# Moving the late x3 write-backs to DRAM (groups 5 to 7) from the sync queue to the scalar queue

A Trainium2 kernel in raw Bass, reviewed for correctness before it was run.

## The reference

~~~python
import numpy as np
import jax
import jax.numpy as jnp
def _softmax(x, axis=-1):
    return jax.nn.softmax(x, axis=axis)
def _gelu(x):
    return jax.nn.gelu(x, approximate=True)
def _silu(x):
    return jax.nn.silu(x)
def _sigmoid(x):
    return jax.nn.sigmoid(x)
def _layernorm(x, axis=-1, eps=1e-05):
    m = jnp.mean(x, axis=axis, keepdims=True)
    v = jnp.var(x, axis=axis, keepdims=True)
    return (x - m) / jnp.sqrt(v + eps)
def _scatter_add(tgt, idx, src, axis=0):
    return tgt.at[idx].add(src)
def _segment_sum(src, seg, n):
    return jax.ops.segment_sum(src, seg, n)
kernel_name = 'mk_conv_seq_d1_conv_nchw256_r4_8e952e'
def setup_inputs(seed: int=0):
    np.random.seed(seed)
    _w = jnp.asarray
    def _rec_inputs():
        import jax
        import jax.numpy as jnp
        _gk = jax.random.key(seed)
        x = -0.000125 + 0.9999 * jax.random.normal(jax.random.fold_in(_gk, 1), (32, 64, 16, 16), jnp.float32)
        return x
    x = _rec_inputs()
    def _L0_conv_setup():
        import jax, jax.numpy as jnp
        from jax import lax
        import numpy as np
        WR = 7
        NH = 4
        FF = 3.0
        def _conv_bn(x, w, s, b, groups=1):
            y = lax.conv_general_dilated(x, w, (1, 1), 'SAME', dimension_numbers=('NCHW', 'OIHW', 'NCHW'), feature_group_count=groups)
            return y * s[None, :, None, None] + b[None, :, None, None]
        def _ffn(x, w1, s1, b1, w2, s2, b2):
            return _conv_bn(jax.nn.relu(_conv_bn(x, w1, s1, b1)), w2, s2, b2)
        def _focus(t):
            n0 = jnp.linalg.norm(t, axis=-1, keepdims=True)
            tp = t ** FF
            return tp / jnp.linalg.norm(tp, axis=-1, keepdims=True) * n0
        def _attn(xw, wq, wkv, pos, scale_p, dwc_w, dwc_b, proj_w, proj_b):
            Bw, N, C = xw.shape
            hd = C // NH
            q = xw @ wq.T
            kv = xw @ wkv.T
            k, v = (kv[..., :C], kv[..., C:])
            k = k + pos
            sc = jax.nn.softplus(scale_p)
            q = (jax.nn.relu(q) + 1e-06) / sc
            k = (jax.nn.relu(k) + 1e-06) / sc
            q, k = (_focus(q), _focus(k))
            heads = lambda t: t.reshape(Bw, N, NH, hd).transpose(0, 2, 1, 3).reshape(Bw * NH, N, hd)
            q, k, v = (heads(q), heads(k), heads(v))
            z = 1.0 / (jnp.einsum('bic,bc->bi', q, k.sum(axis=1)) + 1e-06)
            if N * N * (hd + hd) > hd * hd * (N + N):
                kv2 = jnp.einsum('bjc,bjd->bcd', k, v)
                y = jnp.einsum('bic,bcd,bi->bid', q, kv2, z)
            else:
                qk = jnp.einsum('bic,bjc->bij', q, k)
                y = jnp.einsum('bij,bjd,bi->bid', qk, v, z)
            num = int(round(N ** 0.5))
            fm = v.reshape(-1, num, num, hd).transpose(0, 3, 1, 2)
            fm = lax.conv_general_dilated(fm, dwc_w, (1, 1), 'SAME', dimension_numbers=('NCHW', 'OIHW', 'NCHW'), feature_group_count=hd)
            fm = fm + dwc_b[None, :, None, None]
            y = y + fm.transpose(0, 2, 3, 1).reshape(-1, N, hd)
            y = y.reshape(Bw, NH, N, hd).transpose(0, 2, 1, 3).reshape(Bw, N, C)
            return y @ proj_w.T + proj_b
        def _windowed_attn(x, wq, wkv, pos, scale_p, dwc_w, dwc_b, proj_w, proj_b):
            B, C, H, W = x.shape
            xh = x.transpose(0, 2, 3, 1)
            pb, pr = (-H % WR, -W % WR)
            xh = jnp.pad(xh, ((0, 0), (0, pb), (0, pr), (0, 0)))
            pH, pW = (H + pb, W + pr)
            nH, nW = (pH // WR, pW // WR)
            xw = xh.reshape(B, nH, WR, nW, WR, C).transpose(0, 1, 3, 2, 4, 5)
            xw = xw.reshape(B * nH * nW, WR * WR, C)
            xw = _attn(xw, wq, wkv, pos, scale_p, dwc_w, dwc_b, proj_w, proj_b)
            xh = xw.reshape(B, nH, nW, WR, WR, C).transpose(0, 1, 3, 2, 4, 5).reshape(B, pH, pW, C)
            return xh[:, :H, :W].transpose(0, 3, 1, 2)
        def _forward(x, dw0_w, dw0_s, dw0_b, f0_w1, f0_s1, f0_b1, f0_w2, f0_s2, f0_b2, wq, wkv, pos, scale_p, dwc_w, dwc_b, proj_w, proj_b, dw1_w, dw1_s, dw1_b, f1_w1, f1_s1, f1_b1, f1_w2, f1_s2, f1_b2):
            C = x.shape[1]
            x = x + _conv_bn(x, dw0_w, dw0_s, dw0_b, groups=C)
            x = x + _ffn(x, f0_w1, f0_s1, f0_b1, f0_w2, f0_s2, f0_b2)
            x = x + _windowed_attn(x, wq, wkv, pos, scale_p, dwc_w, dwc_b, proj_w, proj_b)
            x = x + _conv_bn(x, dw1_w, dw1_s, dw1_b, groups=C)
            x = x + _ffn(x, f1_w1, f1_s1, f1_b1, f1_w2, f1_s2, f1_b2)
            return x
        key = jax.random.key(seed)
        ks = iter(jax.random.split(key, 32))
        rn = lambda shape, s=0.02: jax.random.normal(next(ks), shape, jnp.float32) * s
        C, H, B = (64, 16, 32)
        hid, hd = (2 * C, C // NH)
        d = {'x': jax.random.normal(next(ks), (B, C, H, H), jnp.float32)}
        d.update(dw0_w=rn((C, 1, 3, 3)), dw0_s=jnp.ones(C), dw0_b=jnp.zeros(C))
        d.update(f0_w1=rn((hid, C, 1, 1)), f0_s1=jnp.ones(hid), f0_b1=jnp.zeros(hid), f0_w2=rn((C, hid, 1, 1)), f0_s2=jnp.ones(C), f0_b2=jnp.zeros(C))
        d.update(wq=rn((C, C)), wkv=rn((2 * C, C)), pos=rn((1, WR * WR, C)), scale_p=rn((1, 1, C)), dwc_w=rn((hd, 1, 5, 5)), dwc_b=jnp.zeros(hd), proj_w=rn((C, C)), proj_b=jnp.zeros(C))
        d.update(dw1_w=rn((C, 1, 3, 3)), dw1_s=jnp.ones(C), dw1_b=jnp.zeros(C))
        d.update(f1_w1=rn((hid, C, 1, 1)), f1_s1=jnp.ones(hid), f1_b1=jnp.zeros(hid), f1_w2=rn((C, hid, 1, 1)), f1_s2=jnp.ones(C), f1_b2=jnp.zeros(C))
        return d
    _L0_conv_all = _L0_conv_setup()
    _L0_conv_in = {k: v for k, v in _L0_conv_all.items() if k in ('dw0_w', 'dw0_s', 'dw0_b', 'f0_w1', 'f0_s1', 'f0_b1', 'f0_w2', 'f0_s2', 'f0_b2', 'wq', 'wkv', 'pos', 'scale_p', 'dwc_w', 'dwc_b', 'proj_w', 'proj_b', 'dw1_w', 'dw1_s', 'dw1_b', 'f1_w1', 'f1_s1', 'f1_b1', 'f1_w2', 'f1_s2', 'f1_b2')}
    del _L0_conv_all
    return {'x': x, 'L0_conv_dw0_w': _L0_conv_in['dw0_w'], 'L0_conv_dw0_s': _L0_conv_in['dw0_s'], 'L0_conv_dw0_b': _L0_conv_in['dw0_b'], 'L0_conv_f0_w1': _L0_conv_in['f0_w1'], 'L0_conv_f0_s1': _L0_conv_in['f0_s1'], 'L0_conv_f0_b1': _L0_conv_in['f0_b1'], 'L0_conv_f0_w2': _L0_conv_in['f0_w2'], 'L0_conv_f0_s2': _L0_conv_in['f0_s2'], 'L0_conv_f0_b2': _L0_conv_in['f0_b2'], 'L0_conv_wq': _L0_conv_in['wq'], 'L0_conv_wkv': _L0_conv_in['wkv'], 'L0_conv_pos': _L0_conv_in['pos'], 'L0_conv_scale_p': _L0_conv_in['scale_p'], 'L0_conv_dwc_w': _L0_conv_in['dwc_w'], 'L0_conv_dwc_b': _L0_conv_in['dwc_b'], 'L0_conv_proj_w': _L0_conv_in['proj_w'], 'L0_conv_proj_b': _L0_conv_in['proj_b'], 'L0_conv_dw1_w': _L0_conv_in['dw1_w'], 'L0_conv_dw1_s': _L0_conv_in['dw1_s'], 'L0_conv_dw1_b': _L0_conv_in['dw1_b'], 'L0_conv_f1_w1': _L0_conv_in['f1_w1'], 'L0_conv_f1_s1': _L0_conv_in['f1_s1'], 'L0_conv_f1_b1': _L0_conv_in['f1_b1'], 'L0_conv_f1_w2': _L0_conv_in['f1_w2'], 'L0_conv_f1_s2': _L0_conv_in['f1_s2'], 'L0_conv_f1_b2': _L0_conv_in['f1_b2']}
def reference(x, L0_conv_dw0_w, L0_conv_dw0_s, L0_conv_dw0_b, L0_conv_f0_w1, L0_conv_f0_s1, L0_conv_f0_b1, L0_conv_f0_w2, L0_conv_f0_s2, L0_conv_f0_b2, L0_conv_wq, L0_conv_wkv, L0_conv_pos, L0_conv_scale_p, L0_conv_dwc_w, L0_conv_dwc_b, L0_conv_proj_w, L0_conv_proj_b, L0_conv_dw1_w, L0_conv_dw1_s, L0_conv_dw1_b, L0_conv_f1_w1, L0_conv_f1_s1, L0_conv_f1_b1, L0_conv_f1_w2, L0_conv_f1_s2, L0_conv_f1_b2):
    import jax
    import jax.numpy as jnp
    def _L0_conv_ref(x, dw0_w, dw0_s, dw0_b, f0_w1, f0_s1, f0_b1, f0_w2, f0_s2, f0_b2, wq, wkv, pos, scale_p, dwc_w, dwc_b, proj_w, proj_b, dw1_w, dw1_s, dw1_b, f1_w1, f1_s1, f1_b1, f1_w2, f1_s2, f1_b2):
        import jax, jax.numpy as jnp
        from jax import lax
        import numpy as np
        WR = 7
        NH = 4
        FF = 3.0
        def _conv_bn(x, w, s, b, groups=1):
            y = lax.conv_general_dilated(x, w, (1, 1), 'SAME', dimension_numbers=('NCHW', 'OIHW', 'NCHW'), feature_group_count=groups)
            return y * s[None, :, None, None] + b[None, :, None, None]
        def _ffn(x, w1, s1, b1, w2, s2, b2):
            return _conv_bn(jax.nn.relu(_conv_bn(x, w1, s1, b1)), w2, s2, b2)
        def _focus(t):
            n0 = jnp.linalg.norm(t, axis=-1, keepdims=True)
            tp = t ** FF
            return tp / jnp.linalg.norm(tp, axis=-1, keepdims=True) * n0
        def _attn(xw, wq, wkv, pos, scale_p, dwc_w, dwc_b, proj_w, proj_b):
            Bw, N, C = xw.shape
            hd = C // NH
            q = xw @ wq.T
            kv = xw @ wkv.T
            k, v = (kv[..., :C], kv[..., C:])
            k = k + pos
            sc = jax.nn.softplus(scale_p)
            q = (jax.nn.relu(q) + 1e-06) / sc
            k = (jax.nn.relu(k) + 1e-06) / sc
            q, k = (_focus(q), _focus(k))
            heads = lambda t: t.reshape(Bw, N, NH, hd).transpose(0, 2, 1, 3).reshape(Bw * NH, N, hd)
            q, k, v = (heads(q), heads(k), heads(v))
            z = 1.0 / (jnp.einsum('bic,bc->bi', q, k.sum(axis=1)) + 1e-06)
            if N * N * (hd + hd) > hd * hd * (N + N):
                kv2 = jnp.einsum('bjc,bjd->bcd', k, v)
                y = jnp.einsum('bic,bcd,bi->bid', q, kv2, z)
            else:
                qk = jnp.einsum('bic,bjc->bij', q, k)
                y = jnp.einsum('bij,bjd,bi->bid', qk, v, z)
            num = int(round(N ** 0.5))
            fm = v.reshape(-1, num, num, hd).transpose(0, 3, 1, 2)
            fm = lax.conv_general_dilated(fm, dwc_w, (1, 1), 'SAME', dimension_numbers=('NCHW', 'OIHW', 'NCHW'), feature_group_count=hd)
            fm = fm + dwc_b[None, :, None, None]
            y = y + fm.transpose(0, 2, 3, 1).reshape(-1, N, hd)
            y = y.reshape(Bw, NH, N, hd).transpose(0, 2, 1, 3).reshape(Bw, N, C)
            return y @ proj_w.T + proj_b
        def _windowed_attn(x, wq, wkv, pos, scale_p, dwc_w, dwc_b, proj_w, proj_b):
            B, C, H, W = x.shape
            xh = x.transpose(0, 2, 3, 1)
            pb, pr = (-H % WR, -W % WR)
            xh = jnp.pad(xh, ((0, 0), (0, pb), (0, pr), (0, 0)))
            pH, pW = (H + pb, W + pr)
            nH, nW = (pH // WR, pW // WR)
            xw = xh.reshape(B, nH, WR, nW, WR, C).transpose(0, 1, 3, 2, 4, 5)
            xw = xw.reshape(B * nH * nW, WR * WR, C)
            xw = _attn(xw, wq, wkv, pos, scale_p, dwc_w, dwc_b, proj_w, proj_b)
            xh = xw.reshape(B, nH, nW, WR, WR, C).transpose(0, 1, 3, 2, 4, 5).reshape(B, pH, pW, C)
            return xh[:, :H, :W].transpose(0, 3, 1, 2)
        def _forward(x, dw0_w, dw0_s, dw0_b, f0_w1, f0_s1, f0_b1, f0_w2, f0_s2, f0_b2, wq, wkv, pos, scale_p, dwc_w, dwc_b, proj_w, proj_b, dw1_w, dw1_s, dw1_b, f1_w1, f1_s1, f1_b1, f1_w2, f1_s2, f1_b2):
            C = x.shape[1]
            x = x + _conv_bn(x, dw0_w, dw0_s, dw0_b, groups=C)
            x = x + _ffn(x, f0_w1, f0_s1, f0_b1, f0_w2, f0_s2, f0_b2)
            x = x + _windowed_attn(x, wq, wkv, pos, scale_p, dwc_w, dwc_b, proj_w, proj_b)
            x = x + _conv_bn(x, dw1_w, dw1_s, dw1_b, groups=C)
            x = x + _ffn(x, f1_w1, f1_s1, f1_b1, f1_w2, f1_s2, f1_b2)
            return x
        return _forward(x, dw0_w, dw0_s, dw0_b, f0_w1, f0_s1, f0_b1, f0_w2, f0_s2, f0_b2, wq, wkv, pos, scale_p, dwc_w, dwc_b, proj_w, proj_b, dw1_w, dw1_s, dw1_b, f1_w1, f1_s1, f1_b1, f1_w2, f1_s2, f1_b2)
    def _gn(v, G=32, eps=1e-05):
        B_, C_, H_, W_ = v.shape
        g = v.reshape(B_, G, C_ // G, H_, W_)
        m = jnp.mean(g, axis=(2, 3, 4), keepdims=True)
        s = jnp.var(g, axis=(2, 3, 4), keepdims=True)
        return ((g - m) / jnp.sqrt(s + eps)).reshape(v.shape)
    def _ln_c(v, eps=1e-06):
        m = jnp.mean(v, axis=1, keepdims=True)
        s = jnp.var(v, axis=1, keepdims=True)
        return (v - m) / jnp.sqrt(s + eps)
    def _ln_t(v, eps=1e-05):
        m = jnp.mean(v, axis=-1, keepdims=True)
        s = jnp.var(v, axis=-1, keepdims=True)
        return (v - m) / jnp.sqrt(s + eps)
    def _to_tokens(v):
        B_, C_, H_, W_ = v.shape
        return v.reshape(B_, C_, H_ * W_).transpose(0, 2, 1)
    def _from_tokens(t, like):
        B_, C_, H_, W_ = like.shape
        return t.transpose(0, 2, 1).reshape(B_, C_, H_, W_)
    x = _L0_conv_ref(x, L0_conv_dw0_w, L0_conv_dw0_s, L0_conv_dw0_b, L0_conv_f0_w1, L0_conv_f0_s1, L0_conv_f0_b1, L0_conv_f0_w2, L0_conv_f0_s2, L0_conv_f0_b2, L0_conv_wq, L0_conv_wkv, L0_conv_pos, L0_conv_scale_p, L0_conv_dwc_w, L0_conv_dwc_b, L0_conv_proj_w, L0_conv_proj_b, L0_conv_dw1_w, L0_conv_dw1_s, L0_conv_dw1_b, L0_conv_f1_w1, L0_conv_f1_s1, L0_conv_f1_b1, L0_conv_f1_w2, L0_conv_f1_s2, L0_conv_f1_b2)
    return x
_drawn_inputs = setup_inputs
def setup_inputs(seed=0):
    import zlib
    import numpy as np
    out = dict(_drawn_inputs(seed))
    spreads = {'L0_conv_dw0_s': (1.0, 0.6),
     'L0_conv_dw0_b': (0.0, 0.1),
     'L0_conv_f0_s1': (1.0, 0.6),
     'L0_conv_f0_b1': (0.0, 0.457),
     'L0_conv_f0_s2': (1.0, 0.6),
     'L0_conv_f0_b2': (0.0, 0.1),
     'L0_conv_dwc_b': (0.0, 0.535),
     'L0_conv_proj_b': (0.0, 0.1),
     'L0_conv_dw1_s': (1.0, 0.6),
     'L0_conv_dw1_b': (0.0, 0.1),
     'L0_conv_f1_s1': (1.0, 0.6),
     'L0_conv_f1_b1': (0.0, 0.531),
     'L0_conv_f1_s2': (1.0, 0.6),
     'L0_conv_f1_b2': (0.0, 0.1)}
    factors = {'L0_conv_wq': 8.0,
     'L0_conv_wkv': 6.137,
     'L0_conv_pos': 8.0,
     'L0_conv_scale_p': 8.0,
     'L0_conv_dwc_w': 8.0,
     'L0_conv_proj_w': 3.438}
    for name, (base, spread) in spreads.items():
        noise = np.random.default_rng([zlib.crc32(name.encode()), seed]).standard_normal(out[name].shape)
        drawn = base * np.exp(spread * noise) if base else spread * noise
        out[name] = jnp.asarray(drawn.astype(out[name].dtype))
    for name, factor in factors.items():
        out[name] = (out[name] * factor).astype(out[name].dtype)
    return out
~~~

## The kernel before

This version passed the check below.

Parts that the change does not touch are left out, as marked.

~~~python
from contextlib import ExitStack
import numpy as np
import concourse.bass as bass
from concourse import mybir
F32 = mybir.dt.float32
ALU = mybir.AluOpType
ACT = mybir.ActivationFunctionType
AX_X = mybir.AxisListType.X
B, C, HW, HID = 32, 64, 16, 128
NH, HD, WR = 4, 16, 7
PX = HW * HW
NG = 8
GP = 2
GC = GP * PX
TOK = WR * HW
NT = 5
NS = 2 * NT
TC = 2 * C
GAP = PX + HW
RING = 3
TILES = 4
EPS = 1e-6
CONSTS = [("ident", 128), ("mask_band", 128), ("mask_bot", 128), ("head_mask", NH),
          ("win_band", 3), ("win_bot", 6), ("pad_sum", 128)]
FIRST = [("eye3", 32), ("dw0w", 6), ("dw0s", 2), ("dw0b", 1), ("dw1w", 6), ("dw1s", 2), ("dw1b", 1),
         ("f0b1", 1), ("f0b2", 1), ("f1b1", 1), ("f1b2", 1), ("dwcb", 1), ("projb", 1), ("scale", C), ("pos", C), ("mid", 3), ("mids", 1)]
WEIGHTS = [("w1_0", 128), ("f0s1", 128), ("w2_0", C), ("f0s2", C), ("wqk", 128), ("wv", C),
           ("postok", 2 * C), ("proj", 128), ("w1_1", 128), ("f1s1", 128), ("w2_1", C), ("f1s2", C)]
def columns(table):
    at, out = 0, {}
    for name, n in table:
        out[name] = (at, at + n)
        at += n
    return out, at
CCOL, CTOT = columns(CONSTS)
FCOL, FTOT = columns(FIRST)
WCOL, WTOT = columns(WEIGHTS)
def shape_constants():
    c = np.zeros((128, CTOT), np.float32)
    def put(name):
        a, b = CCOL[name]
        return c[:, a:b]
    put("ident")[:] = np.eye(128)
    tok = np.arange(128)
    band_ok = tok < TOK
    wx = np.minimum(tok % HW // WR, 2)
    n_band = tok // HW * WR + tok % HW - WR * wx
    pair, low = tok // 64, tok % 64
    bot_ok = low >= 32
    n_bot = (low // HW - 2) * WR + tok % HW - WR * wx
    same = wx[:, None] == wx[None]
    put("mask_band")[:] = same & band_ok[:, None] & band_ok[None]
    put("mask_bot")[:] = same & bot_ok[:, None] & bot_ok[None] & (pair[:, None] == pair[None])
    put("head_mask")[:] = (tok[:, None] % C // HD) == np.arange(NH)[None]
    put("win_band")[:] = (wx[:, None] == np.arange(3)[None]) & band_ok[:, None]
    for j in range(2):
        put("win_bot")[:, 3 * j:3 * j + 3] = (wx[:, None] == np.arange(3)[None]) & (bot_ok & (pair == j))[:, None]
    n = np.arange(WR * WR)
    right, below = n % WR >= 2, n // WR >= 2
    for row, padding in ((TOK, right), (0, below), (1, right | below)):
        put("pad_sum")[0:WR * WR, row] = padding
    put("mask_band")[TOK] = band_ok & (wx == 2)
    put("mask_bot")[0] = bot_ok & (wx < 2)
    put("mask_bot")[1] = bot_ok & (wx == 2)
    return c, [np.where(ok, n_of, 0) for n_of, ok in ((n_band, band_ok), (n_bot, bot_ok))]
def window_matrix(w):
    t = np.zeros((TOK, HD, TOK), w.dtype)
    for y_out in range(WR):
        for x_out in range(HW):
            for dy in range(5):
                for dx in range(5):
                    y_in, x_in = y_out + dy - 2, x_out + dx - 2
                    if 0 <= y_in < WR and 0 <= x_in < HW and min(x_in // WR, 2) == min(x_out // WR, 2):
                        t[y_in * HW + x_in, :, y_out * HW + x_out] = w[:, 0, dy, dx]
    return t
class Count:
    def __init__(self, sem):
        self.sem, self.n = sem, 0
    def mark(self, ins):
        ins.then_inc(self.sem, 1)
        self.n += 1
        return self.n
def window_block_kernel(nc, x, first, weights, consts, matrix, x3_out, out):
    x_v = x.rearrange("(g i) (e c) h w -> g c (i e) (h w)", i=2 * GP, e=2)
    out_v = out.rearrange("(g j a) c h w -> g (a c) j (h w)", j=GP, a=2)
    with ExitStack() as ctx:
        def sb(name, *shape, dt=F32):
            return ctx.enter_context(nc.sbuf_tensor(name, list(shape), dt))
        def sem(name):
            return ctx.enter_context(nc.semaphore(name))
        ps = ctx.enter_context(nc.psum_tensor("ps", [128, 8 * 512], F32))
        def bank(k, n=1):
            return ps[:, 512 * k:512 * (k + n)]
        P_DW, P_H, P_QK, P_V = 0, 1, 3, 6
        cst = sb("cst", 128, CTOT)
        wts = sb("wts", 128, WTOT)
        fst = sb("fst", 128, FTOT)
        def cc(name, p=128):
            a, b = CCOL[name]
            return cst[0:p, a:b]
        def ww(name, p=128):
            a, b = WCOL[name]
            return wts[0:p, a:b]
        def ff(name, p=128):
            a, b = FCOL[name]
            return fst[0:p, a:b]
        ident = cc("ident")
        xr = sb("xr", 96, RING, 2 * TILES, GAP)
        x3 = sb("x3", 128, 3, GP, GAP)
        part = sb("part", 128, 2, GC)
        mid = sb("mid", 128, 3)
        x1 = sb("x1", 128, 2, GC)
        hid = sb("hid", 128, 2, 2, GC)
        x2 = sb("x2", 128, NG, GC)
        dwr = sb("dwr", 96, 2, 2, 3)
        dwst = sb("dwst", 96, 2, 2, 3, 32)
        w1t = sb("w1t", 128, 2, 128)
        w2t = sb("w2t", 128, 2, C)
        wqk = sb("wqk_bd", 128, 4, C)
        projc = sb("projc", 128, 1)
        sp = sb("sp", 128, 8, C)
        inv = sb("inv", 128, C)
        etile = sb("etile", 128, C)
        pose = sb("pose", 128, NS, C)
        kpad = sb("kpad", 49, 6, C)
        kpn = sb("kpn", 49, 4)
        tqk = sb("tqk", 128, 2, NS, TC)
        kraw = sb("kraw", 128, NS, C)
        sq = sb("sq", 128, NS, TC)
        t3 = sb("t3", 128, 2, NS, TC)
        s6 = sb("s6", 128, NS, TC)
        nrm = sb("nrm", 128, 4, 20)
        foc = sb("foc", 128, 2, 20)
        kf = sb("kf", 128, NS, C)
        vband = sb("vband", 128, NG, 8, C)
        vbot = sb("vbot", 128, NG, 2, C)
        vmb = sb("vmb", 128, 3, 8, C)
        vmt = sb("vmt", 128, 6, 2, C)
        kv = sb("kv", 128, 18, C)
        den = sb("den", 128, 5, 40)
        q2 = sb("q2", 128, NS, C)
        qt = sb("qt", 128, GP, PX)
        y = sb("y", 128, NG, GC)
        tband = sb("tband", TOK, HD, TOK)
        tbot = sb("tbot", 128, HD, 32)
        fmband = sb("fmband", TOK, NG * 8, C)
        fmbot = sb("fmbot", 128, NG * 2, C)
        f_in, w1_in, w2_in, c_in, t_in = sem("f_in"), sem("w1_in"), sem("w2_in"), sem("c_in"), sem("t_in")
        xr_in = [sem(f"xr_in{k}") for k in range(RING)]
        zeroed, xr_zero = sem("zeroed"), sem("xr_zero")
        x3_ready, dw_ps, x1_ready = sem("x3_ready"), sem("dw_ps"), sem("x1_ready")
        h_ps, h_ready, f_ps, res_ready = sem("h_ps"), sem("h_ready"), sem("f_ps"), sem("res_ready")
        qk_ps, v_ps, tq_ready, kraw_ready, tk_ready = sem("qk_ps"), sem("v_ps"), sem("tq_ready"), sem("kraw_ready"), sem("tk_ready")
        sq_ready, t3_ready, s6_ready = sem("sq_ready"), sem("t3_ready"), sem("s6_ready")
        ratio_ready, foc_ready, kf_ready = sem("ratio_ready"), sem("foc_ready"), sem("kf_ready")
        v_ready, vm_ready = sem("v_ready"), sem("vm_ready")
        kv_ps, kv_ready, ks_ps, prod_ready, q2_ready = sem("kv_ps"), sem("kv_ready"), sem("ks_ps"), sem("prod_ready"), sem("q2_ready")
        qt_ps, qt_ready, y_ps, y_ready = sem("qt_ps"), sem("qt_ready"), sem("y_ps"), sem("y_ready")
        fm_ps, fm_ready = sem("fm_ps"), sem("fm_ready")
        tp_ps, ysum_ready, pj_ps = sem("tp_ps"), sem("ysum_ready"), sem("pj_ps")
        stored = sem("stored")
        exp_ready, ln_ready, pad_root, warmed = sem("exp_ready"), sem("ln_ready"), sem("pad_root"), sem("warmed")
        pads_ps, projc_read = sem("pads_ps"), sem("projc_read")
        abs_ready, u_ready, taps_ready, ffn_ready = sem("abs_ready"), sem("u_ready"), sem("taps_ready"), sem("ffn_ready")
        qk_ready, pad_ratio, pads_focused = sem("qk_ready"), sem("pad_ratio"), sem("pads_focused")
        x3_stored = sem("x3_stored")
        dve_step, pads_taken = sem("dve_step"), sem("pads_taken")
        FM_SLOTS = {4: [0, 1, 2, 3, 4], 8: [5, 6, 7, 8, 9]}
        FM_BANK = [1, 2, 1, 2, 1, 1, 2, 1, 2, 1]
        FM_PARTS = [2, 0, 1, 3, 4, 0, 2, 3, 1, 4]
        LAST = NG + 1
        AHEAD = 2
        FM_FIRST = 5
        TAPPED = 12
        DW_BANK = [0, 7] + [0] * 10 + [5, 6, 7, 0]
        def chunk(c):
            return c // 5, FM_PARTS[c]
        def chunks_before(n):
            return sum(len(chunks) for slot, chunks in FM_SLOTS.items() if slot < n)
        def dw_bank(m):
            return bank(DW_BANK[m])
        def turn_bank(g):
            return bank(1 if g < NG - 1 else 3)
        def project_bank(g):
            return bank(2 if g < NG - 1 else 4)
        def loads(m):
            return 48 * len(range(m % RING, m + 1, RING))
        block = ctx.enter_context(nc.Block())
        def taps_of(m, tile, dx):
            v = xr[:, m % RING, :, 0:PX]
            v = v.rearrange("p (j t) n -> p t j n", j=GP) if m < NG else v.rearrange("p (t j) n -> p t j n", j=GP)
            v = v[:, tile].rearrange("p j (h w) -> p j h w", w=HW)
            return v[:, :, :, max(dx, 0):HW + min(dx, 0)]
        @block.sync
        def _(eng):
            eng.dma_start(fst[:, :], first).then_inc(f_in, 16)
            def load(m):
                if m >= RING:
                    eng.wait_ge(dw_ps, m - RING + 1)
                at = xr[:, m % RING, :, :]
                eng.dma_start(at[32:64, :, 0:PX], x_v[m]).then_inc(xr_in[m % RING], 16)
                eng.dma_start(at[0:32, :, HW:PX], x_v[m][:, :, 0:PX - HW]).then_inc(xr_in[m % RING], 16)
                eng.dma_start(at[64:96, :, 0:PX - HW], x_v[m][:, :, HW:PX]).then_inc(xr_in[m % RING], 16)
            def bounce(g):
                eng.wait_ge(x3_ready, g + 1)
                eng.dma_start(x3_out[g], x3[:, g % 3, :, :].rearrange("p j n -> p (j n)")).then_inc(x3_stored, 16)
            def spread(g):
                m = NG + g
                eng.wait_ge(x3_stored, 16 * (g + 1))
                eng.wait_ge(dw_ps, m - RING + 1)
                at = xr[:, m % RING, :, :].rearrange("p (t j) n -> p t (j n)", j=GP)
                n = GP * GAP
                src = x3_out[g].rearrange("(t c) n -> c t n", c=32)
                eng.dma_start(at[32:64], src).then_inc(xr_in[m % RING], 16)
                eng.dma_start(at[0:32, :, HW:n], src[:, :, 0:n - HW]).then_inc(xr_in[m % RING], 16)
                eng.dma_start(at[64:96, :, 0:n - HW], src[:, :, HW:n]).then_inc(xr_in[m % RING], 16)
            def store(g):
                eng.wait_ge(res_ready, NG + g + 1)
                eng.dma_start(out_v[g], y[:, g, :].rearrange("p (j n) -> p j n", j=GP)).then_inc(stored, 16)
            half = WCOL["f0s2"][1]
            load(0)
            eng.dma_start(wts[:, 0:half], weights[:, 0:half]).then_inc(w1_in, 16)
            load(1)
            eng.dma_start(wts[:, half:WTOT], weights[:, half:WTOT]).then_inc(w2_in, 16)
            for m in range(2, NG):
                load(m)
            for g in range(NG):
                bounce(g)
                spread(g)
                if 1 <= g < 4:
                    store(g - 1)
            for g in range(3, NG):
                store(g)
            eng.wait_ge(stored, 16 * NG)
        @block.gpsimd
        def _(eng):
            eng.memset(x3[:, :, :, PX:GAP], 0.0).then_inc(zeroed, 1)
            eng.memset(wqk[:, :, :], 0.0).then_inc(zeroed, 1)
            eng.wait_ge(c_in, 16)
            def mask_band(g):
                eng.wait_ge(v_ready, 2 * (g + 1))
                if g >= 1:
                    eng.wait_ge(kv_ps, g)
                for w in range(3):
                    last = eng.tensor_scalar(vmb[:, w, :, :], vband[:, g, :, :], cc("win_band")[:, w:w + 1], 0.0,
                                             ALU.mult, ALU.add)
                last.then_inc(vm_ready, 1)
            def mask_bot(g):
                eng.wait_ge(v_ready, 2 * (g + 1))
                if g >= 1:
                    eng.wait_ge(kv_ps, g)
                for w in range(6):
                    last = eng.tensor_scalar(vmt[:, w, :, :], vbot[:, g, :, :], cc("win_bot")[:, w:w + 1], 0.0,
                                             ALU.mult, ALU.add)
                last.then_inc(vm_ready, 1)
            for g in range(NG):
                mask_bot(g)
                mask_band(g)
        @block.scalar
        def _(eng):
            def widened(m):
                s = m // NG
                eng.wait_ge(dw_ps, m + 1)
                if m >= 2:
                    eng.wait_ge(res_ready, m - 1)
                eng.activation(x1[:, m % 2, :], dw_bank(m), ACT.Identity, bias=ff(f"dw{s}b")).then_inc(x1_ready, 1)
            def hidden(m):
                s = m // NG
                for a in range(2):
                    eng.wait_ge(h_ps, 2 * m + a + 1)
                    if m >= 2 and a == 0:
                        eng.wait_ge(f_ps, m - 1)
                    eng.activation(hid[:, m % 2, a, :], bank(P_H + a), ACT.Relu,
                                   bias=ff(f"f{s}b1")).then_inc(h_ready, 1)
            def take_v(g):
                eng.wait_ge(v_ps, g + 1)
                src = ps[:, 512 * P_V:512 * P_V + 1024].rearrange("p (a n) -> p a n", a=2)
                eng.activation(vband[:, g, :, :].rearrange("p (t a) c -> p a t c", a=2),
                               src[:, :, 0:4 * C].rearrange("p a (t c) -> p a t c", c=C), ACT.Copy).then_inc(v_ready, 1)
                eng.activation(vbot[:, g, :, :], src[:, :, 4 * C:5 * C], ACT.Copy).then_inc(v_ready, 1)
            def squares(g):
                eng.wait_ge(tq_ready, g + 1)
                eng.wait_ge(tk_ready, g + 1)
                if g >= 1:
                    eng.wait_ge(ratio_ready, g)
                eng.activation(sq[:, :, :], tqk[:, g % 2, :, :], ACT.Square).then_inc(sq_ready, 1)
            def sixth(g):
                eng.wait_ge(t3_ready, g + 1)
                if g >= 1:
                    eng.wait_ge(ratio_ready, g)
                eng.activation(s6[:, :, :], t3[:, g % 2, :, :], ACT.Square).then_inc(s6_ready, 1)
            def ratio(g):
                eng.wait_ge(ratio_ready, g + 1)
                eng.activation(foc[:, g % 2, :], nrm[:, 3, :], ACT.Sqrt).then_inc(foc_ready, 1)
            def take_qt(g):
                eng.wait_ge(qt_ps, g + 1)
                eng.activation(qt[:, :, :], bank(P_V).rearrange("p (j n) -> p j n", j=GP), ACT.Copy).then_inc(qt_ready, 1)
            def take_kv(g):
                eng.wait_ge(kv_ps, g + 1)
                if g >= 1:
                    eng.wait_ge(y_ps, g)
                src = ps[:, 512 * P_QK:512 * P_QK + 1536].rearrange("p (k n) -> p k n", k=3)[:, :, 0:384]
                for h in range(NH):
                    last = eng.activation(kv[:, :, :].rearrange("p (k s) c -> p k (s c)", k=3)[:, :, h:384:NH],
                                          src[:, :, h:384:NH], ACT.Copy, scale=cc("head_mask")[:, h:h + 1])
                last.then_inc(kv_ready, 1)
            def take_y(g):
                eng.wait_ge(y_ps, g + 1)
                eng.activation(y[:, g, :], bank(P_V + 1), ACT.Copy).then_inc(y_ready, 1)
            def take_fm(c):
                eng.wait_ge(fm_ps, c + 1)
                half, part = chunk(c)
                if part < 4:
                    src = bank(FM_BANK[c])[0:TOK].rearrange("p (d s h) -> p s d h", d=4, h=NH)
                    dst = fmband[:, 32 * half:32 * half + 32, 16 * part:16 * part + 16]
                else:
                    src = bank(FM_BANK[c]).rearrange("p (d s h) -> p s d h", d=HD, h=NH)
                    dst = fmbot[:, 8 * half:8 * half + 8, :]
                eng.activation(dst.rearrange("p s (d h) -> p s d h", h=NH), src, ACT.Copy).then_inc(fm_ready, 1)
            eng.wait_ge(f_in, 16)
            eng.wait_ge(abs_ready, 1)
            eng.activation(sp[:, 1, :], sp[:, 0, :], ACT.Exp, scale=-1.0).then_inc(exp_ready, 1)
            eng.wait_ge(u_ready, 1)
            eng.activation(sp[:, 3, :], sp[:, 2, :], ACT.Ln).then_inc(ln_ready, 1)
            eng.wait_ge(w1_in, 16)
            eng.dma_start(cst[:, :], consts).then_inc(c_in, 16)
            widened(0)
            hidden(0)
            eng.wait_ge(pad_ratio, 1)
            eng.activation(kpn[:, 2:3], kpn[:, 3:4], ACT.Sqrt).then_inc(pad_root, 1)
            widened(1)
            hidden(1)
            squares(0)
            widened(2)
            sixth(0)
            hidden(2)
            take_v(0)
            ratio(0)
            widened(3)
            hidden(3)
            eng.dma_start(tband[:, :, :], matrix).then_inc(t_in, 16)
            eng.dma_start(tbot[32:64, :, :], matrix[0:32, :, 0:32]).then_inc(t_in, 16)
            eng.dma_start(tbot[96:128, :, :], matrix[0:32, :, 0:32]).then_inc(t_in, 16)
            eng.wait_ge(c_in, 16)
            for n in range(2, LAST):
                g1, g2 = n - 1, n - 2
                squares(g1)
                take_kv(g2)
                widened(n + AHEAD)
                sixth(g1)
                take_v(g1)
                hidden(n + AHEAD)
                take_qt(g2)
                ratio(g1)
                for k in FM_SLOTS.get(n, []):
                    take_fm(k)
                take_y(g2)
            widened(LAST + AHEAD)
            take_kv(NG - 1)
            take_qt(NG - 1)
            hidden(LAST + AHEAD)
            take_y(NG - 1)
            for m in range(LAST + AHEAD + 1, 2 * NG):
                hidden(m)
        @block.tensor
        def _(eng):
            def conv(m):
                s = m // NG
                eng.wait_ge(xr_in[m % RING], loads(m))
                if m == 0:
                    eng.wait_ge(xr_zero, 2)
                elif m == 2:
                    eng.wait_ge(res_ready, 1)
                elif 2 < m < 12:
                    eng.wait_ge(res_ready, m)
                elif m == 12:
                    eng.wait_ge(kv_ready, NG)
                elif m == 13:
                    eng.wait_ge(qt_ready, NG)
                elif m == 14:
                    eng.wait_ge(y_ready, NG)
                elif m == 15:
                    eng.wait_ge(res_ready, 12)
                if m >= TAPPED:
                    for dx, col, n in ((-1, 15, 1), (1, 0, 1), (-1, 1, 14), (1, 1, 14)):
                        for tile in range(TILES):
                            dst = dw_bank(m)[32 * tile:32 * tile + 32].rearrange("p (r w) -> p r w", w=HW)
                            src = xr[:, m % RING, :, 0:PX].rearrange("p (t j) n -> p t j n", j=GP)
                            src = src[:, tile].rearrange("p j (h w) -> p j h w", w=HW)
                            last = eng.matmul(dst[:, :, col:col + n], dwst[:, s, tile % 2, dx + 1, :],
                                              src[:, :, :, col + dx:col + dx + n],
                                              start=(n == 1 or dx == -1), stop=(n == 1 or dx == 1))
                    last.then_inc(dw_ps, 1)
                    return
                for dx in (0, -1, 1):
                    for tile in range(TILES):
                        dst = dw_bank(m)[32 * tile:32 * tile + 32].rearrange("p (r w) -> p r w", w=HW)
                        last = eng.matmul(dst[:, :, max(-dx, 0):HW - max(dx, 0)], dwst[:, s, tile % 2, dx + 1, :],
                                          taps_of(m, tile, dx), start=(dx == 0), stop=(dx == 1))
                last.then_inc(dw_ps, 1)
            def ffn1(m):
                s = m // NG
                eng.wait_ge(x1_ready, m + 1)
                if m >= 1:
                    eng.wait_ge(h_ready, 2 * m)
                n = m - AHEAD
                if n > min(FM_SLOTS):
                    eng.wait_ge(fm_ready, chunks_before(n))
                if FM_FIRST <= n < LAST:
                    eng.wait_ge(x3_ready, n - FM_FIRST + 1)
                elif n == LAST:
                    eng.wait_ge(x3_ready, 7)
                for a in range(2):
                    p = slice(64 * a, 64 * a + 64)
                    eng.matmul(bank(P_H + a), w1t[p, s, :], x1[p, m % 2, :], start=True, stop=True).then_inc(h_ps, 1)
            def ffn2(m):
                s = m // NG
                for a in range(2):
                    eng.wait_ge(h_ready, 2 * m + a + 1)
                    last = eng.matmul(dw_bank(m)[64 * a:64 * a + 64], w2t[:, s, :], hid[:, m % 2, a, :], start=True, stop=True)
                last.then_inc(f_ps, 1)
            def project_qk(g):
                if g == 0:
                    eng.wait_ge(qk_ready, 1)
                eng.wait_ge(res_ready, g + 1)
                if g == 1:
                    eng.wait_ge(kraw_ready, 1)
                    eng.wait_ge(tq_ready, 1)
                if g >= 2:
                    eng.wait_ge(kv_ready, g - 1)
                for t in range(4):
                    at = PX * (t % 2) + TOK * (t // 2)
                    for a in range(2):
                        p = slice(64 * a, 64 * a + 64)
                        o = 512 * (P_QK + a) + TC * t
                        eng.matmul(ps[:, o:o + TC], x2[p, g, at:at + 128], wqk[p, 2 * a:2 * a + 2, :],
                                   start=True, stop=True)
                for j in range(GP):
                    at, o = PX * j + PX - 64, 512 * (P_QK + 2)
                    last = eng.matmul(ps[64 * j:64 * j + 64, o:o + 2 * TC], x2[:, g, at:at + 64],
                                      wqk[:, :, :].rearrange("p s c -> p (s c)"), start=True, stop=True)
                last.then_inc(qk_ps, 1)
            def pad_sums():
                eng.wait_ge(c_in, 16)
                eng.wait_ge(v_ready, 2)
                eng.wait_ge(pads_focused, 1)
                eng.matmul(bank(7)[:, 447:448], ww("proj"), ff("dwcb"), start=True, stop=True)
                eng.matmul(bank(7)[:, 448:512], cc("pad_sum", 49), kpad[:, 5, :], start=True, stop=True).then_inc(pads_ps, 1)
            def project_v(g):
                if g == 0:
                    eng.wait_ge(res_ready, 2)
                if g >= 1:
                    eng.wait_ge(prod_ready, g)
                for t in range(4):
                    at = PX * (t % 2) + TOK * (t // 2)
                    for a in range(2):
                        p = slice(64 * a, 64 * a + 64)
                        o = 512 * (P_V + a) + C * t
                        eng.matmul(ps[:, o:o + C], x2[p, g, at:at + 128], ww("wv")[p], start=True, stop=True)
                for j in range(GP):
                    at = PX * j + PX - 64
                    for a in range(2):
                        p = slice(64 * a, 64 * a + 64)
                        o = 512 * (P_V + a) + 4 * C
                        last = eng.matmul(ps[64 * j:64 * j + 64, o:o + C], x2[p, g, at:at + 64], ww("wv")[p],
                                          start=True, stop=True)
                last.then_inc(v_ps, 1)
            def key_value(g):
                eng.wait_ge(kf_ready, g + 1)
                eng.wait_ge(vm_ready, 2 * (g + 1))
                if g + 1 < NG:
                    eng.wait_ge(kraw_ready, g + 2)
                    eng.wait_ge(tq_ready, g + 2)
                for t in range(4):
                    b, j = divmod(t, 2)
                    for a in range(2):
                        o = 512 * (P_QK + j) + 192 * b
                        eng.matmul(ps[64 * a:64 * a + 64, o:o + 192], kf[:, 4 * a + t, :],
                                   vmb[:, :, 2 * t + a, :], start=True, stop=True)
                for a in range(2):
                    o = 512 * (P_QK + 2)
                    last = eng.matmul(ps[64 * a:64 * a + 64, o:o + 384], kf[:, 8 + a, :],
                                      vmt[:, :, a, :], start=True, stop=True)
                last.then_inc(kv_ps, 1)
            def key_sum(g):
                eng.wait_ge(kf_ready, g + 1)
                eng.wait_ge(v_ready, 2 * (g + 1))
                if g == 0:
                    eng.wait_ge(projc_read, 1)
                    eng.wait_ge(pads_taken, 1)
                if g >= 1:
                    eng.wait_ge(qt_ready, g)
                    eng.wait_ge(y_ready, g)
                o = 512 * P_V
                eng.matmul(ps[:, o:o + 512], cc("mask_band"), kf[:, 0:8, :].rearrange("p s c -> p (s c)"), start=True, stop=True)
                eng.matmul(ps[:, o + 512:o + 640], cc("mask_bot"), kf[:, 8:10, :].rearrange("p s c -> p (s c)"),
                           start=True, stop=True).then_inc(ks_ps, 1)
            def turn_q(g):
                eng.wait_ge(q2_ready, g + 1)
                eng.wait_ge(v_ready, 2 * min(g + 2, NG))
                v = bank(P_V).rearrange("p (j n) -> p j n", j=GP)
                eng.transpose(v[:, :, PX - 64:PX], q2[:, 8:10, :].rearrange("p s c -> p (s c)"), ident)
                for t in range(4):
                    b, j = divmod(t, 2)
                    last = eng.transpose(v[:, j, TOK * b:TOK * b + TOK], q2[0:TOK, 2 * t:2 * t + 2, :].rearrange("p s c -> p (s c)"), cc("ident", TOK)[:, 0:TOK])
                last.then_inc(qt_ps, 1)
            def attend(g):
                eng.wait_ge(kv_ready, g + 1)
                eng.wait_ge(qt_ready, g + 1)
                for j in range(GP):
                    for wy in range(3):
                        for wx in range(3):
                            slot = (6 * j + 3 * wy + wx if wy < 2 else 12 + 3 * j + wx)
                            ry, rx = slice(WR * wy, min(WR * wy + WR, HW)), slice(WR * wx, min(WR * wx + WR, HW))
                            for a in range(2):
                                p = slice(64 * a, 64 * a + 64)
                                src = qt[p, j, :].rearrange("p (h w) -> p h w", w=HW)[:, ry, rx]
                                dst = ps[p, 512 * (P_V + 1) + PX * j:512 * (P_V + 1) + PX * j + PX]
                                dst = dst.rearrange("p (h w) -> p h w", w=HW)[:, ry, rx]
                                last = eng.matmul(dst, kv[p, slot, :], src, start=True, stop=True)
                last.then_inc(y_ps, 1)
            def window_conv(c):
                half, part = chunk(c)
                if c == 0:
                    eng.wait_ge(t_in, 48)
                same = [k for k in range(c) if FM_BANK[k] == FM_BANK[c]]
                if same:
                    eng.wait_ge(fm_ready, same[-1] + 1)
                eng.wait_ge(v_ready, 8 * (half + 1))
                gs = slice(4 * half, 4 * half + 4)
                out_ps = bank(FM_BANK[c])
                if part < 4:
                    for d in range(4):
                        dc = 4 * part + d
                        last = eng.matmul(out_ps[0:TOK, 128 * d:128 * d + 128], tband[:, dc, :],
                                          vband[0:TOK, gs, :, NH * dc:NH * dc + NH].rearrange("p g s h -> p (g s) h"),
                                          start=True, stop=True)
                else:
                    for dc in range(HD):
                        for p in (slice(32, 64), slice(96, 128)):
                            last = eng.matmul(out_ps[p, 32 * dc:32 * dc + 32], tbot[p, dc, :],
                                              vbot[p, gs, :, NH * dc:NH * dc + NH].rearrange("p g s h -> p (g s) h"),
                                              start=True, stop=True)
                last.then_inc(fm_ps, 1)
            def turn_fm(g):
                if g < 4:
                    eng.wait_ge(fm_ready, chunks_before(g + FM_FIRST))
                    eng.wait_ge(h_ready, 2 * (g + FM_FIRST + AHEAD))
                elif g == NG - 1:
                    eng.wait_ge(kv_ready, NG)
                else:
                    eng.wait_ge(fm_ready, 10)
                    eng.wait_ge(h_ready, 22)
                if g >= 1:
                    eng.wait_ge(ysum_ready, g)
                v = turn_bank(g).rearrange("p (j n) -> p j n", j=GP)
                eng.transpose(v[:, :, PX - 64:PX], fmbot[:, 2 * g:2 * g + 2, :].rearrange("p s c -> p (s c)"), ident)
                for t in range(4):
                    b, j = divmod(t, 2)
                    s = 8 * g + 2 * t
                    last = eng.transpose(v[:, j, TOK * b:TOK * b + TOK],
                                         fmband[:, s:s + 2, :].rearrange("p s c -> p (s c)"), cc("ident", TOK)[:, 0:TOK])
                last.then_inc(tp_ps, 1)
            def project(g):
                eng.wait_ge(ysum_ready, g + 1)
                if g >= 1:
                    eng.wait_ge(x3_ready, g)
                eng.matmul(project_bank(g), ww("proj"), y[:, g, :],
                           start=True, stop=True).then_inc(pj_ps, 1)
# ... lines 570 to 592 left out
            ffn2(3)
            for n in range(2, LAST):
                g1, g2, c = n - 1, n - 2, n - FM_FIRST
                if n > 2:
# ... lines 597 to 600 left out
                key_value(g2)
                conv(n + AHEAD)
                if 0 <= c:
                    project(c)
                project_v(g1)
                ffn1(n + AHEAD)
                turn_q(g2)
                ffn2(n + AHEAD)
                for k in FM_SLOTS.get(n, []):
                    window_conv(k)
# ... lines 611 to 634 left out
        def _(eng):
# ... lines 636 to 733 left out
            def attended(g):
# ... lines 735 to 738 left out
                elif g >= 3:
                    eng.wait_ge(x3_stored, 16 * (g - 2))
                eng.scalar_tensor_tensor(x3[:, g % 3, :, 0:PX], project_bank(g).rearrange("p (j n) -> p j n", j=GP),
                                         projc[:, 0:1], x2[:, g, :].rearrange("p (j n) -> p j n", j=GP),
                                         ALU.add, ALU.add).then_inc(x3_ready, 1)
            def tap_middle(g):
                src = x3[:, g % 3, :, 0:PX]
                dst = part[:, g % 2, :].rearrange("p (j n) -> p j n", j=GP)
                link(eng.tensor_scalar(dst, src, mid[:, 1:2], ff("dw1b"), ALU.mult, ALU.add))
# ... lines 748 to 822 left out
            residual(3)
            for n in range(2, LAST):
                g1, g2, c = n - 1, n - 2, n - FM_FIRST
                if n > 2:
# ... lines 827 to 845 left out
                k_focus(g1)
                residual(n + AHEAD)
            add_fm(4)
            q_dot(7)
# ... lines 850 to 872 left out
def kernel(**inputs):
# ... lines 874 to 913 left out
    aps = [nc.dram_tensor(n, a.shape, mybir.dt.from_np(a.dtype), kind="ExternalInput").ap() for n, a in arrays.items()]
    out = nc.dram_tensor("out", f["x"].shape, F32, kind="ExternalOutput").ap()
    x3_out = nc.dram_tensor("x3_out", (NG, 128, GP * GAP), F32, kind="Internal").ap()
    window_block_kernel(nc, *aps, x3_out, out)
    r = run_bass_kernel_spmd(nc, [arrays], core_ids=[0])
    return r.results[0]["out"]
~~~

## The change

Each x3 group is written to the DRAM scratch `x3_out` and read back in three row-shifted copies for the second depthwise convolution. The sync queue did both steps for every group, so the write of group g+1 stood behind the waits of `spread(g)`. The change leaves groups 0 to 4 on sync and has the scalar engine issue the writes of groups 5, 6 and 7 as soon as `x3_ready` allows. The late writes can then overlap the earlier spreads and shorten the tail.

~~~diff
--- before.py
+++ after.py
@@ -224,9 +224,10 @@
             eng.dma_start(wts[:, half:WTOT], weights[:, half:WTOT]).then_inc(w2_in, 16)
             for m in range(2, NG):
                 load(m)
             for g in range(NG):
-                bounce(g)
+                if g < 5:
+                    bounce(g)
                 spread(g)
                 if 1 <= g < 4:
                     store(g - 1)
             for g in range(3, NG):
@@ -354,14 +355,21 @@
                 ratio(g1)
                 for k in FM_SLOTS.get(n, []):
                     take_fm(k)
                 take_y(g2)
+            def write_back(g):
+                eng.wait_ge(x3_ready, g + 1)
+                eng.dma_start(x3_out[g], x3[:, g % 3, :, :].rearrange("p j n -> p (j n)")).then_inc(x3_stored, 16)
             widened(LAST + AHEAD)
             take_kv(NG - 1)
             take_qt(NG - 1)
+            write_back(5)
+            write_back(6)
             hidden(LAST + AHEAD)
             take_y(NG - 1)
-            for m in range(LAST + AHEAD + 1, 2 * NG):
+            hidden(LAST + AHEAD + 1)
+            write_back(7)
+            for m in range(LAST + AHEAD + 2, 2 * NG):
                 hidden(m)
         @block.tensor
         def _(eng):
             def conv(m):
~~~

## The check

The check is the build for the chip, then a run in the instruction-level simulator with its race detector on. The run must end, and the outputs must be finite and agree with the reference within bounds. The ways it can end:

A. it passes
B. a data race: two accesses to the same memory (SBUF, PSUM or DRAM) that nothing orders, a PSUM bank conflict among them
C. a semaphore race: a wait that different increments can meet, or an increment or clear that is not ordered with a wait and can change what the wait sees
D. deadlock or hang: instructions wait on each other for ever, whether the build finds the cycle, the simulator stops, or the run times out
E. NaN or inf turns up in an output or on the way
F. wrong values: finite, but they differ from the reference by more than the check allows
G. a read of memory that was never written or still holds another tile's data, or an access out of bounds
H. the build refuses the kernel: no space, an operand or instruction that the hardware rules do not allow, or a check of the builder such as low-precision accumulation
I. the chip stops the program with an error

## The review, before the run

**Semaphore `x3_stored` (highest risk).** Before the change one queue raised it, and the writes were serial. `bounce(g)` was followed by `spread(g)`, which opens with `eng.wait_ge(x3_stored, 16 * (g + 1))`. Bounce g+1 was therefore issued only after bounce g had fully landed, and each threshold named one exact set of DMAs.

Now sync raises it for groups 0 to 4 and scalar for groups 5 to 7. The total is still 8 × 16 = 128, but the thresholds no longer identify their writers.

- `spread(3)` still proves 64, so groups 0 to 3 have landed.
- Sync then issues `store(2)`, which waits for `res_ready` 11, then `bounce(4)`, which waits for `x3_ready` 5. `spread(4)` waits for 80.
- On scalar, `write_back(5)` waits only for `x3_ready` 6, which `attended(5)` raises.
- By the visible wait, `attended(5)` needs `x3_stored` 16 × (5 − 2) = 48. It does not need 80.

So `bounce(4)` and `write_back(5)` can be in flight together. From 64, the count can reach 80 through the increments of either or through a mixture. A DMA's 16 is made of separate engine completions, and the Trainium skill's DMA page ("DMA: Bandwidth & Descriptors") warns that two in-flight DMAs sharing a semaphore can satisfy a wait meant for one of them.

Two waits depend on 80 meaning group 4. `spread(4)` reads `x3_out[4]`. `attended(7)` overwrites x3 slot 7 % 3 = 1, which `bounce(4)` reads.

The same fault recurs within scalar. `write_back(5)` and `write_back(6)` are adjacent, and the second waits only for `x3_ready` 7. `attended(6)` needs `x3_stored` 64, so nothing makes group 5 land first. `spread(5)` at 96 can pass on partial completions of group 6.

**Could a hidden edge close this?** The tail of the tensor program is not shown. If `conv(12)` stood before `project(5)`, then `x3_ready` 6 would follow `spread(4)`. That is unlikely: `ffn1(11)` waits for `x3_ready` 7, so projections 5 and 6 precede it, and putting `conv(12)` among them would stall the engine on a DRAM round trip. It would also remove the overlap the change is after. It would still not order group 6 behind group 5.

**Deadlock.** `write_back(5)` and `write_back(6)` stand before `hidden(11)`. That already waits for `ffn1(11)`, which waits for `x3_ready` 7, so they add no later dependency. The `y_ready` 8 from `take_y(7)` was already behind `hidden(11)`. `write_back(7)` stands after `take_y(7)` and `hidden(12)`. It would block only if `attended(7)` needed `hidden(13)` or later, which the group order makes improbable.

**x3 buffer.** Slots 2, 0 and 1 serve groups 5, 6 and 7. No later group overwrites them, so these write-backs need no slot release. The `x3_ready` wait orders each read after the vector write, as it did on sync. The zero gap columns are no worse ordered than before, because the first groups still go through the same chain.

**x3_out and xr.** Each group has its own DRAM row. `spread` keeps its `dw_ps` wait before reusing an `xr` slot, and the `xr_in` counts stay at 48 per load.

**Legality, shapes, numerics.** A plain float32 copy from the scalar queue is already used for `cst` and `tband`. The source and destination patterns match the old ones. No arithmetic or PSUM access changed.

The place that deserves the least trust is the `x3_stored` threshold in `spread(4)`, with `spread(5)` and `attended(7)` next to it. Separate semaphores for the late groups would make it sound. If the detector follows only the order that happens to occur, the run could pass with correct values.

A 14%, B 9%, C 69%, D 5%, E 0.5%, F 1%, G 0.5%, H 0.5%, I 0.5%.

Forecast: C.

## The result

The version failed with a semaphore race.

~~~text
SemaphoreRace: Activation (I-552) increments semaphore 158:x3_stored from 80 to 96 and is not ordered after SP (I-121)'s wait for it >= 80, which can be met by SP (I-119) (incremented it to 80) and also by this update: on hardware the wait may pass after either.
~~~

## The repair

A later version passed the same check. Against the failing version:

~~~diff
--- before.py
+++ after.py
@@ -158,18 +158,19 @@
         qt_ps, qt_ready, y_ps, y_ready = sem("qt_ps"), sem("qt_ready"), sem("y_ps"), sem("y_ready")
         fm_ps, fm_ready = sem("fm_ps"), sem("fm_ready")
         tp_ps, ysum_ready, pj_ps = sem("tp_ps"), sem("ysum_ready"), sem("pj_ps")
         stored = sem("stored")
         exp_ready, ln_ready, pad_root, warmed = sem("exp_ready"), sem("ln_ready"), sem("pad_root"), sem("warmed")
         pads_ps, projc_read = sem("pads_ps"), sem("projc_read")
         abs_ready, u_ready, taps_ready, ffn_ready = sem("abs_ready"), sem("u_ready"), sem("taps_ready"), sem("ffn_ready")
         qk_ready, pad_ratio, pads_focused = sem("qk_ready"), sem("pad_ratio"), sem("pads_focused")
         x3_stored = sem("x3_stored")
+        x3_back = [sem(f"x3_back{k}") for k in range(3)]
         dve_step, pads_taken = sem("dve_step"), sem("pads_taken")
         FM_SLOTS = {4: [0, 1, 2, 3, 4], 8: [5, 6, 7, 8, 9]}
         FM_BANK = [1, 2, 1, 2, 1, 1, 2, 1, 2, 1]
         FM_PARTS = [2, 0, 1, 3, 4, 0, 2, 3, 1, 4]
         LAST = NG + 1
         AHEAD = 2
         FM_FIRST = 5
         TAPPED = 12
         DW_BANK = [0, 7] + [0] * 10 + [5, 6, 7, 0]
@@ -200,19 +201,22 @@
                 at = xr[:, m % RING, :, :]
                 eng.dma_start(at[32:64, :, 0:PX], x_v[m]).then_inc(xr_in[m % RING], 16)
                 eng.dma_start(at[0:32, :, HW:PX], x_v[m][:, :, 0:PX - HW]).then_inc(xr_in[m % RING], 16)
                 eng.dma_start(at[64:96, :, 0:PX - HW], x_v[m][:, :, HW:PX]).then_inc(xr_in[m % RING], 16)
             def bounce(g):
                 eng.wait_ge(x3_ready, g + 1)
                 eng.dma_start(x3_out[g], x3[:, g % 3, :, :].rearrange("p j n -> p (j n)")).then_inc(x3_stored, 16)
             def spread(g):
                 m = NG + g
-                eng.wait_ge(x3_stored, 16 * (g + 1))
+                if g < 5:
+                    eng.wait_ge(x3_stored, 16 * (g + 1))
+                else:
+                    eng.wait_ge(x3_back[g - 5], 16)
                 eng.wait_ge(dw_ps, m - RING + 1)
                 at = xr[:, m % RING, :, :].rearrange("p (t j) n -> p t (j n)", j=GP)
                 n = GP * GAP
                 src = x3_out[g].rearrange("(t c) n -> c t n", c=32)
                 eng.dma_start(at[32:64], src).then_inc(xr_in[m % RING], 16)
                 eng.dma_start(at[0:32, :, HW:n], src[:, :, 0:n - HW]).then_inc(xr_in[m % RING], 16)
                 eng.dma_start(at[64:96, :, 0:n - HW], src[:, :, HW:n]).then_inc(xr_in[m % RING], 16)
             def store(g):
                 eng.wait_ge(res_ready, NG + g + 1)
@@ -352,19 +356,19 @@
                 take_v(g1)
                 hidden(n + AHEAD)
                 take_qt(g2)
                 ratio(g1)
                 for k in FM_SLOTS.get(n, []):
                     take_fm(k)
                 take_y(g2)
             def write_back(g):
                 eng.wait_ge(x3_ready, g + 1)
-                eng.dma_start(x3_out[g], x3[:, g % 3, :, :].rearrange("p j n -> p (j n)")).then_inc(x3_stored, 16)
+                eng.dma_start(x3_out[g], x3[:, g % 3, :, :].rearrange("p j n -> p (j n)")).then_inc(x3_back[g - 5], 16)
             widened(LAST + AHEAD)
             take_kv(NG - 1)
             take_qt(NG - 1)
             write_back(5)
             write_back(6)
             hidden(LAST + AHEAD)
             take_y(NG - 1)
             hidden(LAST + AHEAD + 1)
             write_back(7)
~~~

## Which parts matter

Each of these was run through the same check:

- only the part of the repair at lines 167 to 167 (from `dve_step, pads_taken = sem("dve_step"), sem("pads_taken")`) of the failing version: failed with a semaphore race, as before
- the repair without its part at lines 209 to 209 (from `eng.wait_ge(x3_stored, 16 * (g + 1))`) of the failing version: deadlocked ("DeadlockException: Deadlock detected! / simulate(): machine quiescent with 5 timeline(s) still parked — deadlock: /   core 0 I-126: parked on SemWait { wait: SyncWait { sync_type: semaphore, id: 158, ant_name: Some("x3_stored"), wait_mode: sem_ge_imm, wait_value: Some(96), wait_reg: None }, receive_overhead_ns: 0 }")
- the repair without its part at lines 361 to 361 (from `eng.dma_start(x3_out[g], x3[:, g % 3, :, :].rearrange("p j n -> p (j n`) of the failing version: failed with a semaphore race, as before

## Why

**The fault.** Two queues raise one count. In sync's loop, `if g < 5:` leaves `bounce(0)` to `bounce(4)` on sync. Each raises `x3_stored` by 16, so sync's share is 5 × 16 = 80. The scalar engine's `write_back(5)`, `write_back(6)` and `write_back(7)` raise the same semaphore by 48 more. `spread(g)` still waits on the running total, `eng.wait_ge(x3_stored, 16 * (g + 1))`.

Sync's only wait for 80 is the one in `spread(4)`, so that is SP I-121. I-119 brings the count to 80 and I-552 raises it from 80 to 96. These fit sync's fifth write, `bounce(4)`, and scalar's first, `write_back(5)`.

In the recorded run group 4's own write met the wait. The complaint is that nothing forces this. The wait that `write_back(5)` itself carries is `eng.wait_ge(x3_ready, g + 1)`, which is 6. `attended(5)` raises that, and its visible wait on the store count is 16 × (5 − 2) = 48. Neither is an edge from the wait in `spread(4)`. The waits before it in scalar's program reach back, as far as the printed lines show, through `widened(11)` to `spread(3)` and no further.

So at a count of 64, either group 4 or group 5 can supply the next 16. If group 5 does, `spread(4)` goes on without proof that `x3_out[4]` has been written.

Before the change the one queue supplied the missing edge. `bounce(5)` stood behind the wait of `spread(4)` in program order, so the total of 80 could only mean groups 0 to 4.

**What the repair does.** It has three parts, and the partial runs separate them.

- The declaration `x3_back = [sem(f"x3_back{k}") for k in range(3)]` does nothing alone. With only that part, the same kind of race was reported.
- Moving the increment to `x3_back[g - 5]` takes the foreign increments off `x3_stored`. With this part left out, the run still failed with a semaphore race.
- The new branch in `spread` waits for `x3_back[g - 5]` to reach 16. With this part left out, the run deadlocked. `spread(5)` still wanted `x3_stored` at 96, while only sync's five increments, 80 in all, remained. No cycle is involved: the tool shows the waiter parked on 96, and no increment above 80 is left in the code.

The increment and the wait therefore have to move together.

This is a cure and not a silencing. After it, `x3_stored` has one issuing queue, whose writes are again serial through `spread`. Its value 80 means groups 0 to 4. That also restores the meaning of the wait in `attended(7)`, 16 × (7 − 2) = 80, which guards x3 slot 1 while `bounce(4)` reads it. Each late group has a semaphore with one DMA and one full increment.

The placement of the three write-backs in scalar's program is not at fault. The repair leaves it as it was.

**Not settled.** The message names only the wait for 80. `write_back(5)` and `write_back(6)` also shared the count with no visible edge between them. A single extra semaphore for all three groups would leave that pair open; this was not run. The wait for 64 in `spread(3)` is not open to `write_back(5)`: on scalar it stands behind `widened(11)`, which waits for `dw_ps` 12, and the twelfth convolution needs a load that sync issues after that wait.

## On a chip

It could do harm: if the two writes overlap, `spread(4)` may load `x3_out[4]` before it has fully landed, giving wrong values with no error. This rests on the code and on the Trainium skill's page "DMA: Bandwidth & Descriptors", which reports that a shared semaphore let a wait pass early on trn2 and stale data be read. How often the two writes would overlap in this kernel is not shown.

## The review in hindsight

The review was right in cause and letter. The deciding step was to ask which DMAs can make up 80. It set the wait in `spread(4)` against the prerequisites it found for `write_back(5)`, which are `x3_ready` 6 and, through `attended(5)`, a store count of 48. It concluded that "the thresholds no longer identify their writers". The tool names that same wait and a scalar increment beside a sync one.

It also looked for a hidden edge that could have closed the race before settling. The separate semaphores it proposed for the late groups are what the repair uses.

One step was right but given without its reason: "`spread(3)` still proves 64, so groups 0 to 3 have landed." The store count that `attended(5)` waits for, 48, would not show this. The edge is in scalar's program order: `write_back(5)` stands behind `widened(11)`, whose wait for `dw_ps` 12 needs a convolution whose input was loaded after the wait for 64 in `spread(3)`.

The reservation that a detector might follow only the order that occurs did not hold. The race was reported although sync's own increment had brought the count to 80.

## What to carry to other kernels

When part of a stream of DMAs moves to another queue, recheck every wait on the semaphore they share: a running total names particular transfers only while something orders the later increments after the earlier waits, or after the increments that those waits count. List, for each threshold, every increment that could make it up, and find the edge that excludes the wrong ones. If there is none, give each moved transfer a semaphore of its own, and move increment and wait together: here, moving only the increment deadlocked and moving only the wait left the race.
